# A change to a kernel

A Trainium2 kernel in raw Bass. Each change is traced through the code before it is run; then its result is given, and at the end why.

## The inputs

From the reference program:

~~~python
kernel_name = 'mk_prb_d1_jaxref_r8_197b30'
_drawn_inputs = setup_inputs
def setup_inputs(seed: int=0):
    np.random.seed(seed)
    _w = jnp.asarray
    def _L0_attn_setup():
        import jax, jax.numpy as jnp
        import numpy as np
        import math
        HIDDEN = 128
        HEADS = 16
        HEAD_DIM = HIDDEN // HEADS
        key = jax.random.key(seed)
        ks = jax.random.split(key, 7)
        B, S = (2, 256)
        scale = 1.0 / math.sqrt(HIDDEN)
        return {'x': jax.random.normal(ks[0], (B, S, HIDDEN), dtype=jnp.float32), 'Wq': jax.random.normal(ks[1], (HIDDEN, HIDDEN), dtype=jnp.float32) * scale, 'Wk': jax.random.normal(ks[2], (HIDDEN, HIDDEN), dtype=jnp.float32) * scale, 'Wv': jax.random.normal(ks[3], (HIDDEN, HIDDEN), dtype=jnp.float32) * scale, 'Wo': jax.random.normal(ks[4], (HIDDEN, HIDDEN), dtype=jnp.float32) * scale, 'quantum_phase': jax.random.normal(ks[5], (HEADS, HEAD_DIM), dtype=jnp.float32), 'quantum_amplitude': jnp.ones((HEADS, HEAD_DIM), dtype=jnp.float32)}
    _L0_attn_in = _L0_attn_setup()
    def _L0_ffn_setup():
        import jax, jax.numpy as jnp
        import numpy as np
        TOP_K = 2
        key = jax.random.key(seed)
        k1, k2, k3, k4 = jax.random.split(key, 4)
        B, S, H, F, E = (2, 256, 128, 352, 8)
        hidden_states = jax.random.normal(k1, (B, S, H), dtype=jnp.float32)
        wqkv = jax.random.normal(k2, (3 * E, H), dtype=jnp.float32) * 0.02
        w1 = jax.random.normal(k3, (E, 2 * F, H), dtype=jnp.float32) * 0.02
        w2 = jax.random.normal(k4, (E, H, F), dtype=jnp.float32) * 0.02
        return {'hidden_states': hidden_states, 'wqkv': wqkv, 'w1': w1, 'w2': w2}
    _L0_ffn_in = _L0_ffn_setup()
    _d = {'L0_attn_x': _L0_attn_in['x'], 'L0_attn_Wq': _L0_attn_in['Wq'], 'L0_attn_Wk': _L0_attn_in['Wk'], 'L0_attn_Wv': _L0_attn_in['Wv'], 'L0_attn_Wo': _L0_attn_in['Wo'], 'L0_attn_quantum_phase': _L0_attn_in['quantum_phase'], 'L0_attn_quantum_amplitude': _L0_attn_in['quantum_amplitude'], 'L0_ffn_wqkv': _L0_ffn_in['wqkv'], 'L0_ffn_w1': _L0_ffn_in['w1'], 'L0_ffn_w2': _L0_ffn_in['w2']}
    _x0 = _d['L0_attn_x']
    _d['L0_attn_x'] = jax.random.normal(jax.random.fold_in(jax.random.key(seed), 1), (1, 2048, 128), dtype=_x0.dtype)
    del _x0
    return _d
def setup_inputs(seed=0):
    import zlib
    import numpy as np
    out = dict(_drawn_inputs(seed))
    spreads = {'L0_attn_quantum_amplitude': (1.0, 0.6)}
    factors = {'L0_attn_Wq': 3.564,
     'L0_attn_Wk': 3.18,
     'L0_attn_quantum_phase': 3.175,
     'L0_ffn_wqkv': 8.0,
     'L0_ffn_w1': 8.0,
     'L0_ffn_w2': 8.0}
    for name, (base, spread) in spreads.items():
        noise = np.random.default_rng([zlib.crc32(name.encode()), seed]).standard_normal(out[name].shape)
        drawn = base * np.exp(spread * noise) if base else spread * noise
        out[name] = jnp.asarray(drawn.astype(out[name].dtype))
    for name, factor in factors.items():
        out[name] = (out[name] * factor).astype(out[name].dtype)
    return out
~~~

## The kernel

This version passes the check below. Parts that the changes do not touch are left out, as marked.

~~~python
from contextlib import ExitStack
import numpy as np
import concourse.bass as bass
from concourse import mybir
F32 = mybir.dt.float32
BF16 = mybir.dt.bfloat16
ALU = mybir.AluOpType
ACT = mybir.ActivationFunctionType
AX = mybir.AxisListType.X
P = 128
S = 2048
DM = 128
H = 16
D = 8
E = 8
F = 352
NT = S // P
CW = 512
NC = S // CW
FCH = [(0, 128), (128, 128), (256, 96)]
NF = len(FCH)
ROWS = 2 * D
KQ = 6 * ROWS
KS = KQ + 2
STEPS = NT
CREDIT = 2
TURNED = 1
ADDED = NC
ISQ8 = float(1.0 / np.sqrt(D))
TWO_PI = 2.0 * np.pi
PI_A = 6.28125
PI_B = float(np.float32(2.0 ** -20 * np.floor((TWO_PI - PI_A) * 2.0 ** 20)))
PI_C = float(TWO_PI - PI_A - PI_B)
ROUND = 12582912.0
PI_DOWN = 3.1415925
LOWEST = -3.0e38
EPS = 1e-5
SCORE_BANKS, O_BANK, T_BANK, M_BANK = 0, 4, 5, 6
LEAD = 12
def build(nc, x, Wq, Wk, Wv, Wo, phase, amp, wqkv, w1, w2, ident_in, desc_in, cs_in, out):
    scratch = nc.dram_tensor("qk_parts", [2, 3, H, ROWS, S], BF16, kind="Internal").ap()
    x_v = x.rearrange("a (t p) d -> p (a t) d", p=P)
    out_v = out.rearrange("a (t p) d -> p (a t) d", p=P)
    with ExitStack() as ctx:
        def sb(name, shape, dt):
            return ctx.enter_context(nc.sbuf_tensor(name, shape, dt))
        def sem(name):
            return ctx.enter_context(nc.semaphore(name))
        acc = sb("acc", [P, NT, DM], F32)
        xnT = sb("xnT", [P, S + 1], F32)
        big = sb("big", [P, 4, S], F32)
        rotated = [big[:, i, :] for i in range(4)]
        xn = big[:, 3, :].rearrange("p (t d) -> p t d", d=DM)
        probs = big[:, 0:2, :].rearrange("p a (b c n) -> p a b c n", b=2, c=2)
        attn = big[:, 2, :].rearrange("p (t d) -> p t d", d=DM)
        parts = sb("parts", [P, 4, 3, S], BF16)
        cs = sb("cs", [P, S], F32)
        ident = sb("ident", [P, P], F32)
        desc = sb("desc", [P, E], F32)
        wmat = sb("wmat", [P, 4, DM], F32)
        wo_mod = sb("wo_mod", [P, DM], F32)
        wqkv_sb = sb("wqkv_sb", [3 * E, DM], F32)
        wqkvT = sb("wqkvT", [P, 3 * E], F32)
        stats = sb("stats", [P, NT, 6], F32)
        mv = sb("mv", [P, NT, 2], F32)
        ve = sb("ve", [P, 4, NT], F32)
# ... lines 67 to 84 left out
        m4 = sb("m4", [P, NT, NC], F32)
# ... lines 86 to 92 left out
        ps = ctx.enter_context(nc.psum_tensor("ps", [P, 8, CW], F32))
        x_in = [sem(f"x_in{i}") for i in range(4)]
        ident_ld, const_ld, wmat_ld, phase_ld, cs_ld = (sem(n) for n in ("ident_ld", "const_ld", "wmat_ld", "phase_ld", "cs_ld"))
        w_ld = [sem(f"w_ld{i}") for i in range(2)]
        dve_step, var_ready, sd_ready, xn_ready = (sem(n) for n in ("dve_step", "var_ready", "sd_ready", "xn_ready"))
        xt_ps, xt_ready, wrap_ready = (sem(n) for n in ("xt_ps", "xt_ready", "wrap_ready"))
        ang_ready, sin_ready, mod_ready = (sem(n) for n in ("ang_ready", "sin_ready", "mod_ready"))
        wqkv_ps, wqkv_ready, mix_ps, mix_ready = (sem(n) for n in ("wqkv_ps", "wqkv_ready", "mix_ps", "mix_ready"))
        gexp_in, gexp_out, pw_ready = (sem(n) for n in ("gexp_in", "gexp_out", "pw_ready"))
        proj_ps, rot_ready, v_ps, v_ready, ones_ready = (sem(n) for n in ("proj_ps", "rot_ready", "v_ps", "v_ready", "ones_ready"))
        split_step, parts_ready, scratch_wr = (sem(n) for n in ("split_step", "parts_ready", "scratch_wr"))
        tr_ready, wT_ready = sem("tr_ready"), sem("wT_ready")
        a_ready, g_ready, silu_ready, hid_ready, y_ready, y_added = (
            sem(n) for n in ("a_ready", "g_ready", "silu_ready", "hid_ready", "y_ready", "y_added"))
        aug_ld, score_ready, exp_done, pv_done, vh_ready = (
            sem(n) for n in ("aug_ld", "score_ready", "exp_done", "pv_done", "vh_ready"))
        m_ready, m_reduced, mx_ready, mxT_ready, shift_hi, shift_ready, shift_ld = (
            sem(n) for n in ("m_ready", "m_reduced", "mx_ready", "mxT_ready", "shift_hi", "shift_ready", "shift_ld"))
        o_copied, ot_ready, half_ready, sum_ready, rden_ready, attn_ready = (
            sem(n) for n in ("o_copied", "ot_ready", "half_ready", "sum_ready", "rden_ready", "attn_ready"))
        at_ps, at_ready, fin_ps, fin_ready, out_wr, wo_ready = (
            sem(n) for n in ("at_ps", "at_ready", "fin_ps", "fin_ready", "out_wr", "wo_ready"))
        block = ctx.enter_context(nc.Block())
        def head_steps():
            first = [(0, s) for s in range(3)]
            def body(h0, last):
                steps = [(h0, 0, s) for s in range(3, STEPS)] + [(h0 + 1, 1, s) for s in range(STEPS)]
                return steps if last else steps + [(h0 + 2, 0, s) for s in range(3)]
            return [(h, 0, s) for h, s in first], body
        first_steps, pair_steps = head_steps()
        def run_steps(eng, step):
            for h, par, s in first_steps:
                step(h, par, s, True, False)
            with eng.Fori(0, H // 2 - 1) as pr:
                for h, par, s in pair_steps(pr * 2, False):
                    step(h, par, s, False, False)
            for h, par, s in pair_steps(H - 2, True):
                step(h, par, s, False, h == H - 1)
        @block.sync
        def _(sp):
            for i in range(4):
                sp.dma_start(acc[:, 4 * i:4 * i + 4, :], x_v[:, 4 * i:4 * i + 4, :]).then_inc(x_in[i], 16)
            sp.dma_start(ident[:], ident_in).then_inc(ident_ld, 16)
            sp.dma_start(desc[:], desc_in).then_inc(const_ld, 16)
            sp.dma_start(wqkv_sb[:], wqkv).then_inc(const_ld, 16)
            for i, w in enumerate((Wq, Wk, Wv, Wo)):
                sp.dma_start(wmat[:, i, :], w).then_inc(wmat_ld, 16)
            for src, at in ((phase, 0), (amp, 1)):
                for g in range(2):
                    for half in range(2):
                        sp.dma_start(ang[64 * half:64 * half + 64, at, g:g + 1],
                                     src[8 * g:8 * g + 8, :].rearrange("h (d o) -> (h d) o", o=1)).then_inc(phase_ld, 16)
                sp.dma_start(ang[:, at, 2:3], src.rearrange("h (d o) -> (h d) o", o=1)).then_inc(phase_ld, 16)
            def load_expert(e, par):
                for b in range(2):
                    sp.dma_start(w1raw[:, par, NF * b:NF * b + 2, :],
                                 w1[e, F * b:F * b + 256, :].rearrange("(c p) h -> p c h", p=P)).then_inc(w_ld[par], 16)
                    sp.dma_start(w1raw[0:96, par, NF * b + 2, :], w1[e, F * b + 256:F * b + F, :]).then_inc(w_ld[par], 16)
                sp.dma_start(w2raw[:, par, :], w2[e]).then_inc(w_ld[par], 16)
            load_expert(0, 0)
            load_expert(1, 1)
            sp.dma_start(cs[:], cs_in).then_inc(cs_ld, 16)
            with sp.Fori(0, E // 2 - 1) as pr:
                for par in range(2):
# ... lines 157 to 167 left out
            def load_head(h, par):
                q_parts, k_parts = (0, 0, 0, 1, 1, 2), (0, 1, 2, 0, 1, 0)
                for buf, which, order in ((qa[par], 0, q_parts), (ka[par], 1, k_parts)):
                    for b, part in enumerate(order):
                        sp.dma_start(buf[ROWS * b:ROWS * b + ROWS, :], scratch[which, part, h, :, :]).then_inc(aug_ld, 16)
            def load_shift(h, par, half):
                sp.wait_ge(shift_ready, h * 2 + half + 1)
                for r in range(2):
                    sp.dma_start(qa[par][KQ + r:KQ + r + 1, 1024 * half:1024 * half + 1024].rearrange("o (t p) -> o t p", p=P),
                                 shift[:, r, :]).then_inc(shift_ld, 16)
            load_head(0, 0)
            load_shift(0, 0, 0)
            def step(h, par, s, first, last):
                if s == 0 and not last:
                    sp.wait_ge(score_ready, h * (2 * STEPS))
                    load_head(h + 1, 1 - par)
                if s == 5:
                    load_shift(h, par, 1)
                if s == 13 and not last:
                    load_shift(h + 1, 1 - par, 0)
            run_steps(sp, step)
            for q in range(4):
                sp.wait_ge(fin_ready, q + 1)
                sp.dma_start(out_v[:, 4 * q:4 * q + 4, :], acc[:, 4 * q:4 * q + 4, :]).then_inc(out_wr, 16)
            sp.wait_ge(out_wr, 4 * 16)
        @block.gpsimd
        def _(pool):
            nc.gpsimd.memset(vaug[:], 1.0).then_inc(ones_ready, 1)
            nc.gpsimd.memset(vh[:], 0.0).then_inc(ones_ready, 1)
            done = 0
            for i in range(4):
                pool.wait_ge(rot_ready, 4 * (i + 1))
                for part in range(3):
                    nc.gpsimd.tensor_copy(parts[:, i, part, :], rotated[i]).then_inc(split_step if part < 2 else parts_ready, 1)
                    if part < 2:
                        done += 1
                        pool.wait_ge(split_step, done)
                        nc.gpsimd.tensor_tensor(rotated[i], rotated[i], parts[:, i, part, :], ALU.subtract).then_inc(split_step, 1)
                        done += 1
                        pool.wait_ge(split_step, done)
            def head_values(h, par):
                nc.gpsimd.tensor_copy(vh[:, par, :, 0:D + 1], vaug[:, bass.ds(h, 1), :, :].rearrange("p o t d -> p (o t) d")).then_inc(vh_ready, 1)
            pool.wait_ge(v_ready, 4)
            pool.wait_ge(ones_ready, 4)
            head_values(0, 0)
            def step(h, par, s, first, last):
                if s == 1 and not last:
                    pool.wait_ge(pv_done, h * STEPS + CREDIT)
                    head_values(h + 1, 1 - par)
            run_steps(pool, step)
        @block.scalar
        def _(act):
            act.sem_inc(wT_ready, CREDIT)
            act.sem_inc(silu_ready, CREDIT)
            act.sem_inc(exp_done, CREDIT)
            act.wait_ge(var_ready, 1)
            nc.scalar.activation(ve[:, 1, :], ve[:, 0, :], ACT.Sqrt).then_inc(sd_ready, 1)
            act.wait_ge(ang_ready, 1)
            nc.scalar.activation(ang[:, 5, :], ang[:, 4, :], ACT.Sin, scale=0.5).then_inc(sin_ready, 1)
            act.wait_ge(wqkv_ps, 1)
            nc.scalar.copy(wqkvT[:], ps[:, 2, 0:3 * E]).then_inc(wqkv_ready, 1)
            for c in range(NC):
                act.wait_ge(xt_ps, c + 1)
                nc.scalar.copy(xnT[:, CW * c:CW * c + CW], ps[:, c % 2, :]).then_inc(xt_ready, 1)
            act.wait_ge(xt_ready, 1)
            nc.scalar.copy(xnT[:, S:S + 1], xnT[:, 0:1]).then_inc(wrap_ready, 1)
            act.wait_ge(ones_ready, 4)
            for q in range(4):
                act.wait_ge(v_ps, q + 1)
                nc.scalar.copy(vaug[:, :, 4 * q:4 * q + 4, 0:D],
                               ps[:, 6 + q % 2, :].rearrange("p (t h d) -> p h t d", t=4, h=H)).then_inc(v_ready, 1)
            def expert_weights(e, par):
                for b in range(NF):
                    act.wait_ge(tr_ready, e * NF + b + 1)
                    bank = 6 + (NF * par + b) % 2
                    if b < 2:
                        nc.scalar.copy(w1T[:, par, F * b:F * b + F], ps[:, bank, 0:F]).then_inc(wT_ready, 1)
                    else:
                        nc.scalar.copy(w2T[:, par, 0:2, :], ps[:, bank, 0:2 * DM].rearrange("p (c h) -> p c h", h=DM))
                        nc.scalar.copy(w2T[0:96, par, 2, :], ps[0:96, bank, 2 * DM:3 * DM]).then_inc(wT_ready, 1)
            expert_weights(0, 0)
            for r in range(2):
                act.wait_ge(gexp_in, r + 1)
                if r == 0:
                    nc.scalar.activation(pair[:], pair[:], ACT.Exp).then_inc(gexp_out, 1)
                else:
                    nc.scalar.activation(top[:, 5, :], top[:, 4, :], ACT.Exp).then_inc(gexp_out, 1)
            def expert(e, par, last):
                for k in range(NC * NF):
                    f = k % NF
                    n = e * (NC * NF) + k
                    rows = FCH[f][1]
                    act.wait_ge(a_ready, n + 1)
                    act.wait_ge(hid_ready, n - 1 + CREDIT)
                    nc.scalar.activation(silu[0:rows, k % 2, :], ps[0:rows, k % 2, :], ACT.Silu).then_inc(silu_ready, 1)
                if not last:
                    expert_weights(e + 1, 1 - par)
# ... lines 265 to 269 left out
            def copy_out(unit, steps_done):
                act.wait_ge(pv_done, steps_done + CREDIT)
                act.wait_ge(ot_ready, unit + TURNED)
                nc.scalar.copy(osb[:], ps[:, O_BANK, :]).then_inc(o_copied, 1)
            def step(h, par, s, first, last):
                g = h * STEPS + s
                for b in range(2):
                    act.wait_ge(score_ready, g * 2 + b + 1)
                    act.wait_ge(pv_done, g - 1 + CREDIT)
                    nc.scalar.activation(probs[:, s % 2, b, :, :], ps[:, 2 * b:2 * b + 2, :], ACT.Exp, scale=ISQ8).then_inc(exp_done, 1)
                if s == 0 and not first:
                    copy_out(h * 2 - 1, g)
                if s == 8:
                    copy_out(h * 2, g)
            run_steps(act, step)
            copy_out(2 * H - 1, H * STEPS)
            for q in range(4):
                act.wait_ge(at_ps, q + 1)
                nc.scalar.copy(attnT[:, CW * q:CW * q + CW], ps[:, q, :]).then_inc(at_ready, 1)
        @block.vector
        def _(dve):
            chain = [0]
            def then(ins):
                chain[0] += 1
                ins.then_inc(dve_step, 1)
                dve.wait_ge(dve_step, chain[0])
            dve.sem_inc(m_reduced, CREDIT)
            dve.sem_inc(sum_ready, TURNED)
            dve.sem_inc(attn_ready, TURNED)
            dve.sem_inc(hid_ready, CREDIT)
            dve.sem_inc(y_added, ADDED)
            for i in range(2):
                nc.vector.memset(ka[i][KQ:KS, :], 1.0).then_inc(ones_ready, 1)
            for t in range(NT):
                if t % 4 == 0:
                    dve.wait_ge(x_in[t // 4], 16)
                ins = nc.vector.bn_stats(stats[:, t, :], acc[:, t, :])
            then(ins)
            for t in range(NT):
                ins = nc.vector.bn_aggr(mv[:, t, :], stats[:, t, :])
            then(ins)
            nc.vector.tensor_scalar(ve[:, 0, :], mv[:, :, 1], EPS, None, ALU.add).then_inc(var_ready, 1)
            dve.wait_ge(sd_ready, 1)
            then(nc.vector.reciprocal(rstd[:], ve[:, 1, :]))
# ... lines 314 to 333 left out
            def over_j(ap):
                return ap.unsqueeze(3).to_broadcast([P, NT, E, E])
            def over_e(ap):
                return ap.unsqueeze(2).to_broadcast([P, NT, E, E])
            def by_token(ap):
                return ap.unsqueeze(2).to_broadcast([P, NT, E])
# ... lines 340 to 344 left out
            dve.wait_ge(gexp_out, 1)
            then(nc.vector.tensor_reduce(gate[:, 1, :, :], pair[:], AX, ALU.add))
            then(nc.vector.tensor_tensor(pair[:], pair[:], over_e(mix[:, :, 2 * E:3 * E]), ALU.mult))
            then(nc.vector.tensor_reduce(gate[:, 2, :, :], pair[:], AX, ALU.add))
            then(nc.vector.reciprocal(gate[:, 3, :, :], gate[:, 1, :, :]))
            then(nc.vector.tensor_tensor(gate[:, 4, :, :], gate[:, 2, :, :], gate[:, 3, :, :], ALU.mult))
            dve.wait_ge(const_ld, 2 * 16)
            order = desc[:].unsqueeze(1).to_broadcast([P, NT, E])
            for r, (logits, mask) in enumerate(((4, 5), (6, 7))):
                then(nc.vector.tensor_reduce(top[:, r, :], gate[:, logits, :, :], AX, ALU.max))
                then(nc.vector.tensor_tensor(gate[:, 0, :, :], gate[:, logits, :, :], by_token(top[:, r, :]), ALU.is_equal))
                then(nc.vector.tensor_tensor(gate[:, 1, :, :], gate[:, 0, :, :], order, ALU.mult))
                then(nc.vector.tensor_reduce(top[:, 2 + r, :], gate[:, 1, :, :], AX, ALU.max))
# ... lines 358 to 374 left out
            def add_output(e, c):
                n = e * NC + c
                dve.wait_ge(y_ready, n + 1 + CREDIT)
                dve.wait_ge(y_added, n - NC + 1 + ADDED)
                for k in range(4):
                    t = 4 * c + k
                    ins = nc.vector.scalar_tensor_tensor(acc[:, t, :], ps[:, 4 + c % 2, DM * k:DM * k + DM],
                                                         pw[:, bass.ds(e, 1), t:t + 1].rearrange("p o t -> p (o t)"),
                                                         acc[:, t, :], ALU.mult, ALU.add)
                ins.then_inc(y_added, 1)
            def expert(e):
                for c in range(NC):
                    for f in range(NF):
                        n = e * (NC * NF) + c * NF + f
                        k = c * NF + f
                        rows = FCH[f][1]
                        dve.wait_ge(silu_ready, n + 1 + CREDIT)
                        dve.wait_ge(g_ready, n + 1)
                        if f == 0:
                            dve.wait_ge(y_ready, e * NC + c - 1 + CREDIT)
                        nc.vector.tensor_tensor(hid[0:rows, c % 2, f, :], silu[0:rows, k % 2, :], ps[0:rows, 2 + k % 2, :],
                                                ALU.mult).then_inc(hid_ready, 1)
                        if f == 1 and c > 0:
                            add_output(e, c - 1)
                add_output(e, NC - 1)
            with dve.Fori(0, E // 2) as pr:
                for par in range(2):
                    expert(pr * 2 + par)
            def tile_max(h, i):
                for c in range(NC):
                    m = (h * NT + i) * NC + c
                    dve.wait_ge(m_ready, m + 1)
                    nc.vector.tensor_reduce(m4[:, i, c:c + 1], ps[:, M_BANK + c % 2, :], AX, ALU.max).then_inc(m_reduced, 1)
            def half_max(h, half):
                dve.wait_ge(m_reduced, (h * NT + 8 * half + 8) * NC + CREDIT)
                nc.vector.tensor_reduce(mx[:, half, :], m4[:, 8 * half:8 * half + 8, :], AX, ALU.max).then_inc(mx_ready, 1)
            def make_shift(h, half):
                n = h * 2 + half
                dve.wait_ge(mxT_ready, n + 1)
                dve.wait_ge(shift_ld, n * 32)
                nc.vector.tensor_scalar(shift[:, 0, :], ps[0:8, T_BANK, 0:P], -1.0, None, ALU.mult).then_inc(shift_hi, 1)
                dve.wait_ge(shift_hi, n + 1)
                nc.vector.scalar_tensor_tensor(shift[:, 1, :], ps[0:8, T_BANK, 0:P], -1.0, shift[:, 0, :],
                                               ALU.mult, ALU.subtract).then_inc(shift_ready, 1)
            def normalise(h, u):
                unit = h * 2 + u
                turned = ps[:, T_BANK, :].rearrange("p (b g d) -> p b g d", b=4, g=4)
                dve.wait_ge(ot_ready, unit + 1 + TURNED)
                dve.wait_ge(attn_ready, unit + TURNED)
                nc.vector.tensor_copy(half_sum[:], turned[:, :, 2:4, 0:D + 1]).then_inc(half_ready, 1)
                dve.wait_ge(half_ready, unit + 1)
                nc.vector.tensor_tensor(sums[:], turned[:, :, 0:2, 0:D + 1], half_sum[:], ALU.add).then_inc(sum_ready, 1)
                dve.wait_ge(sum_ready, unit + 1 + TURNED)
                nc.vector.reciprocal(rden[:], sums[:, :, :, D:D + 1]).then_inc(rden_ready, 1)
                dve.wait_ge(rden_ready, unit + 1)
                nc.vector.tensor_tensor(attn[:, 8 * u:8 * u + 8, bass.ds(h * D, D)].rearrange("p (c b) d -> p b c d", c=2),
                                        sums[:, :, :, 0:D], rden[:].to_broadcast([P, 4, 2, D]), ALU.mult).then_inc(attn_ready, 1)
            for i in range(LEAD):
                tile_max(0, i)
                if i == 7:
                    half_max(0, 0)
                if i == 9:
                    make_shift(0, 0)
            def step(h, par, s, first, last):
                if s < 4:
                    tile_max(h, s + LEAD)
                elif not last:
                    tile_max(h + 1, s - 4)
                if s == 3:
                    half_max(h, 1)
                if s == 11 and not last:
                    half_max(h + 1, 0)
                if s == 2 and not first:
                    normalise(h - 1, 1)
                if s == 10:
                    normalise(h, 0)
                if s == 5:
                    make_shift(h, 1)
                if s == 13 and not last:
                    make_shift(h + 1, 0)
            run_steps(dve, step)
            normalise(H - 1, 1)
            for q in range(4):
                dve.wait_ge(fin_ps, q + 1)
                nc.vector.tensor_tensor(acc[:, 4 * q:4 * q + 4, :], acc[:, 4 * q:4 * q + 4, :],
                                        ps[:, 4 + q, :].rearrange("p (t d) -> p t d", t=4), ALU.add).then_inc(fin_ready, 1)
        @block.tensor
        def _(pe):
            pe.sem_inc(y_ready, CREDIT)
            pe.sem_inc(pv_done, CREDIT)
            pe.sem_inc(ot_ready, TURNED)
            pe.wait_ge(ident_ld, 16)
            pe.wait_ge(const_ld, 2 * 16)
            nc.tensor.transpose(ps[:, 2, 0:3 * E], wqkv_sb[:], ident[0:3 * E, 0:3 * E]).then_inc(wqkv_ps, 1)
            for c in range(NC):
                if c >= 2:
                    pe.wait_ge(xt_ready, c - 1)
                for k in range(4):
                    pe.wait_ge(xn_ready, 4 * c + k + 1)
                    ins = nc.tensor.transpose(ps[:, c % 2, P * k:P * k + P], xn[:, 4 * c + k, :], ident[:])
                ins.then_inc(xt_ps, 1)
            pe.wait_ge(wqkv_ready, 1)
            pe.wait_ge(xt_ready, NC)
            for t in range(NT):
                ins = nc.tensor.matmul(ps[:, 3, 3 * E * t:3 * E * t + 3 * E], xnT[:, P * t:P * t + P], wqkvT[:], start=True, stop=True)
# ... lines 480 to 490 left out
            def expert_weights(e, par):
                pe.wait_ge(w_ld[par], (e - par) * 40 + 80)
                for b in range(NF):
                    bank = 6 + (NF * par + b) % 2
                    pe.wait_ge(wT_ready, e * NF + b - 1 + CREDIT)
                    for f, (f0, n) in enumerate(FCH):
                        if b < 2:
                            ins = nc.tensor.transpose(ps[:, bank, f0:f0 + n], w1raw[0:n, par, NF * b + f, :], ident[0:n, 0:n])
                        else:
                            ins = nc.tensor.transpose(ps[0:n, bank, DM * f:DM * f + DM], w2raw[:, par, f0:f0 + n], ident[:])
                    ins.then_inc(tr_ready, 1)
# ... lines 502 to 513 left out
            def expert_out(e, par, c):
                n = e * NC + c
                pe.wait_ge(hid_ready, n * NF + NF + CREDIT)
                pe.wait_ge(y_added, n - 1 + ADDED)
                for k in range(4):
                    for f, (f0, rows) in enumerate(FCH):
                        ins = nc.tensor.matmul(ps[:, 4 + c % 2, DM * k:DM * k + DM], hid[0:rows, c % 2, f, P * k:P * k + P],
                                               w2T[0:rows, par, f, :], start=f == 0, stop=f == NF - 1)
                ins.then_inc(y_ready, 1)
            def expert(e, par, last):
                pe.wait_ge(wT_ready, e * NF + NF + CREDIT)
                for c in range(NC):
                    for f, (f0, rows) in enumerate(FCH):
                        k = c * NF + f
                        n = e * (NC * NF) + k
                        pe.wait_ge(silu_ready, n - 1 + CREDIT)
                        pe.wait_ge(hid_ready, n - 1 + CREDIT)
                        for b, ready in ((0, a_ready), (1, g_ready)):
                            nc.tensor.matmul(ps[0:rows, 2 * b + k % 2, :], w1T[:, par, F * b + f0:F * b + f0 + rows],
                                             xnT[:, CW * c:CW * c + CW], start=True, stop=True).then_inc(ready, 1)
                        if f == 0 and c > 0:
                            expert_out(e, par, c - 1)
                if not last:
                    expert_weights(e + 1, 1 - par)
                expert_out(e, par, NC - 1)
            with pe.Fori(0, E // 2 - 1) as pr:
                for par in range(2):
                    expert(pr * 2 + par, par, False)
            expert(E - 2, 0, False)
            expert(E - 1, 1, True)
            pe.wait_ge(hid_ready, E * NC * NF + CREDIT)
            pe.wait_ge(y_added, E * NC + ADDED)
            def scores(h, par, s):
                g = h * STEPS + s
                u, k = s // 8, s % 8
                if k == 0:
                    pe.wait_ge(shift_ld, (h * 2 + u + 1) * 32)
                for b in range(2):
                    t = 2 * k + b
                    pe.wait_ge(exp_done, g * 2 + b - 1 + CREDIT)
                    for c in range(2):
                        col = CW * (2 * u + c)
                        ins = nc.tensor.matmul(ps[:, SCORE_BANKS + 2 * b + c, :], ka[par][:, P * t:P * t + P],
                                               qa[par][:, col:col + CW], start=True, stop=True)
                    ins.then_inc(score_ready, 1)
                    yield
            def max_scores(h, par, i):
                for c in range(NC):
                    m = (h * NT + i) * NC + c
                    pe.wait_ge(m_reduced, m - 1 + CREDIT)
                    nc.tensor.matmul(ps[:, M_BANK + c % 2, :], qa[par][0:KQ, P * i:P * i + P],
                                     ka[par][0:KQ, CW * c:CW * c + CW], start=True, stop=True).then_inc(m_ready, 1)
                    yield
            def weighted_values(h, par, s):
                g = h * STEPS + s
                u, k = s // 8, s % 8
                if s == 0:
                    pe.wait_ge(vh_ready, h + 1)
                if k == 0:
                    pe.wait_ge(o_copied, h * 2 + u)
                pe.wait_ge(exp_done, g * 2 + 2 + CREDIT)
                for b in range(2):
                    for c in range(2):
                        col = 32 * (2 * b + c)
                        ins = nc.tensor.matmul(ps[col:col + 32, O_BANK, :], vh[:, par, 2 * k + b, :], probs[:, s % 2, b, c, :],
                                               start=k == 0, stop=k == 7, tile_position=(0, col))
                ins.then_inc(pv_done, 1)
            def turn_max(h, half):
                pe.wait_ge(mx_ready, h * 2 + half + 1)
                if not (isinstance(h, int) and h == 0 and half == 0):
                    pe.wait_ge(sum_ready, h * 2 + half - 1 + TURNED)
                nc.tensor.transpose(ps[0:8, T_BANK, 0:P], mx[:, half, :], ident[:]).then_inc(mxT_ready, 1)
            def turn_out(h, u):
                unit = h * 2 + u
                pe.wait_ge(o_copied, unit + 1)
                pe.wait_ge(shift_ready, unit + 1)
                pe.wait_ge(sum_ready, unit + TURNED)
                for b in range(4):
                    ins = nc.tensor.transpose(ps[:, T_BANK, P * b:P * b + P], osb[:, P * b:P * b + P], ident[:])
                ins.then_inc(ot_ready, 1)
            def all_of(gen):
                for _ in gen:
                    pass
            pe.wait_ge(aug_ld, 12 * 16)
            pe.wait_ge(ones_ready, 4)
            for i in range(LEAD):
                all_of(max_scores(0, 0, i))
                if i == 8:
                    turn_max(0, 0)
            def step(h, par, s, first, last):
                if s == 4 and not last:
                    pe.wait_ge(aug_ld, h * 192 + 384)
                sc = scores(h, par, s)
                ms = max_scores(h, par, s + LEAD) if s < 4 else iter(()) if last else max_scores(h + 1, 1 - par, s - 4)
                next(sc)
                next(ms, None)
                next(sc)
                next(ms, None)
                if s > 0:
                    weighted_values(h, par, s - 1)
                elif not first:
                    weighted_values(h - 1, 1 - par, STEPS - 1)
                all_of(sc)
                all_of(ms)
                if s == 2 and not first:
                    turn_out(h - 1, 1)
                if s == 10:
                    turn_out(h, 0)
                if s == 5:
                    turn_max(h, 1)
                if s == 13 and not last:
                    turn_max(h + 1, 0)
            run_steps(pe, step)
            weighted_values(H - 1, 1, STEPS - 1)
            turn_out(H - 1, 1)
            pe.wait_ge(attn_ready, 2 * H + TURNED)
            pe.wait_ge(wo_ready, 1)
            for q in range(4):
                for k in range(4):
# ... lines 633 to 640 left out
_INS = ["L0_attn_x", "L0_attn_Wq", "L0_attn_Wk", "L0_attn_Wv", "L0_attn_Wo", "L0_attn_quantum_phase",
        "L0_attn_quantum_amplitude", "L0_ffn_wqkv", "L0_ffn_w1", "L0_ffn_w2"]
def kernel(**inputs):
    import concourse.bacc as _bacc
    from concourse.bass_utils import run_bass_kernel_spmd as _run
    angle = 2.0 * np.pi * np.arange(S, dtype=np.float64) / S
    rows = np.stack([np.cos(angle), np.sin(angle)]).astype(np.float32)
    shape_constants = {
        "identity": np.eye(P, dtype=np.float32),
        "descending": np.tile(np.arange(E, 0, -1, dtype=np.float32), (P, 1)),
        "cos_sin": np.repeat(rows, P // 2, axis=0),
    }
    nc = _bacc.Bacc("TRN2", target_bir_lowering=False, num_devices=1)
    arrays, args = {}, []
    for name in _INS:
        arrays[f"in_{name}"] = np.ascontiguousarray(inputs[name])
    arrays.update(shape_constants)
    for name, a in arrays.items():
        args.append(nc.dram_tensor(name, a.shape, mybir.dt.from_np(a.dtype), kind="ExternalInput").ap())
    out = nc.dram_tensor("out", (1, S, DM), F32, kind="ExternalOutput").ap()
# ... lines 661 to 664 left out
~~~

## The check

Each version is built for the chip and then run in the instruction-level simulator with its race detector on. The run must end, and the outputs must be finite and agree with the reference within bounds. A version can fail by a data race, a semaphore race, a deadlock, NaN or inf, wrong values, a read of memory that it has not written, or a refusal by the build. The simulator fills memory that was never written with NaN and refuses most reads of bytes that still belong to an earlier tile.

## Change 1, to the kernel above

~~~diff
--- before.py
+++ after.py
@@ -36,8 +36,11 @@
 LOWEST = -3.0e38
 EPS = 1e-5
 SCORE_BANKS, O_BANK, T_BANK, M_BANK = 0, 4, 5, 6
+SPAN, BELOW = 130.0, 62.0
+SQ8 = float(np.sqrt(D))
+SLACK = 1.02
 LEAD = 12
-def build(nc, x, Wq, Wk, Wv, Wo, phase, amp, wqkv, w1, w2, ident_in, desc_in, cs_in, out):
+def build(nc, x, Wq, Wk, Wv, Wo, phase, amp, wqkv, w1, w2, ident_in, desc_in, cs_in, sel_in, out):
     scratch = nc.dram_tensor("qk_parts", [2, 3, H, ROWS, S], BF16, kind="Internal").ap()
     x_v = x.rearrange("a (t p) d -> p (a t) d", p=P)
     out_v = out.rearrange("a (t p) d -> p (a t) d", p=P)
@@ -57,6 +60,17 @@
         cs = sb("cs", [P, S], F32)
         ident = sb("ident", [P, P], F32)
         desc = sb("desc", [P, E], F32)
+        sel = sb("sel", [P, 8], F32)
+        sel16 = sb("sel16", [P, 3, 8], BF16)
+        squares = [big[:, i, 0:S // 2].bitcast(BF16) for i in range(4)]
+        kmean = sb("kmean", [P, 2], F32)
+        ones = sb("ones", [P, P], F32)
+        knorm = sb("knorm", [P, 2, H], F32)
+        kdiag = sb("kdiag", [H, 2, H], F32)
+        bound = sb("bound", [P, 3, NT, H], F32)
+        use_max = sb("use_max", [P, H], F32)
+        flags = sb("flags", [1, H], mybir.dt.int32)
+        other = sb("other", [P, H, NT], F32)
         wmat = sb("wmat", [P, 4, DM], F32)
         wo_mod = sb("wo_mod", [P, DM], F32)
         wqkv_sb = sb("wqkv_sb", [3 * E, DM], F32)
@@ -99,8 +113,11 @@
         ang_ready, sin_ready, mod_ready = (sem(n) for n in ("ang_ready", "sin_ready", "mod_ready"))
         wqkv_ps, wqkv_ready, mix_ps, mix_ready = (sem(n) for n in ("wqkv_ps", "wqkv_ready", "mix_ps", "mix_ready"))
         gexp_in, gexp_out, pw_ready = (sem(n) for n in ("gexp_in", "gexp_out", "pw_ready"))
+        norm_parts, kmean_ready = sem("norm_parts"), sem("kmean_ready")
         proj_ps, rot_ready, v_ps, v_ready, ones_ready = (sem(n) for n in ("proj_ps", "rot_ready", "v_ps", "v_ready", "ones_ready"))
         split_step, parts_ready, scratch_wr = (sem(n) for n in ("split_step", "parts_ready", "scratch_wr"))
+        norms_ps, kmax_in, kmaxT_ps, kdiag_ready, kmax_ps, use_ready, use_ps, flags_ready = (
+            sem(n) for n in ("norms_ps", "kmax_in", "kmaxT_ps", "kdiag_ready", "kmax_ps", "use_ready", "use_ps", "flags_ready"))
         tr_ready, wT_ready = sem("tr_ready"), sem("wT_ready")
         a_ready, g_ready, silu_ready, hid_ready, y_ready, y_added = (
             sem(n) for n in ("a_ready", "g_ready", "silu_ready", "hid_ready", "y_ready", "y_added"))
@@ -113,27 +130,31 @@
         at_ps, at_ready, fin_ps, fin_ready, out_wr, wo_ready = (
             sem(n) for n in ("at_ps", "at_ready", "fin_ps", "fin_ready", "out_wr", "wo_ready"))
         block = ctx.enter_context(nc.Block())
-        def head_steps():
-            first = [(0, s) for s in range(3)]
-            def body(h0, last):
-                steps = [(h0, 0, s) for s in range(3, STEPS)] + [(h0 + 1, 1, s) for s in range(STEPS)]
-                return steps if last else steps + [(h0 + 2, 0, s) for s in range(3)]
-            return [(h, 0, s) for h, s in first], body
-        first_steps, pair_steps = head_steps()
+        def part_a(h, par):
+            return [(h, par, t) for t in range(NT - LEAD)]
+        def part_b(h, par):
+            return [(h, par, t) for t in range(NT - LEAD, STEPS)]
+        def run_heads(eng, run):
+            run("a", part_a(0, 0), True, False)
+            with eng.Fori(0, H // 2 - 1) as pr:
+                for par in range(2):
+                    run("b", part_b(pr * 2 + par, par), False, False)
+                    run("a", part_a(pr * 2 + par + 1, 1 - par), False, False)
+            run("b", part_b(H - 2, 0), False, False)
+            run("a", part_a(H - 1, 1), False, True)
+            run("b", part_b(H - 1, 1), False, True)
         def run_steps(eng, step):
-            for h, par, s in first_steps:
-                step(h, par, s, True, False)
-            with eng.Fori(0, H // 2 - 1) as pr:
-                for h, par, s in pair_steps(pr * 2, False):
-                    step(h, par, s, False, False)
-            for h, par, s in pair_steps(H - 2, True):
-                step(h, par, s, False, h == H - 1)
+            def run(part, steps, first, last):
+                for h, par, t in steps:
+                    step(h, par, t, first, last)
+            run_heads(eng, run)
         @block.sync
         def _(sp):
             for i in range(4):
                 sp.dma_start(acc[:, 4 * i:4 * i + 4, :], x_v[:, 4 * i:4 * i + 4, :]).then_inc(x_in[i], 16)
             sp.dma_start(ident[:], ident_in).then_inc(ident_ld, 16)
             sp.dma_start(desc[:], desc_in).then_inc(const_ld, 16)
+            sp.dma_start(sel[:], sel_in).then_inc(const_ld, 16)
             sp.dma_start(wqkv_sb[:], wqkv).then_inc(const_ld, 16)
             for i, w in enumerate((Wq, Wk, Wv, Wo)):
                 sp.dma_start(wmat[:, i, :], w).then_inc(wmat_ld, 16)
@@ -194,21 +215,27 @@
         def _(pool):
             nc.gpsimd.memset(vaug[:], 1.0).then_inc(ones_ready, 1)
             nc.gpsimd.memset(vh[:], 0.0).then_inc(ones_ready, 1)
+            pool.wait_ge(const_ld, 3 * 16)
+            nc.gpsimd.tensor_copy(sel16[:, 0, :], sel[:]).then_inc(norm_parts, 1)
             done = 0
             for i in range(4):
                 pool.wait_ge(rot_ready, 4 * (i + 1))
                 for part in range(3):
                     nc.gpsimd.tensor_copy(parts[:, i, part, :], rotated[i]).then_inc(split_step if part < 2 else parts_ready, 1)
+                    if part == 2:
+                        pool.wait_ge(parts_ready, i + 1)
                     if part < 2:
                         done += 1
                         pool.wait_ge(split_step, done)
                         nc.gpsimd.tensor_tensor(rotated[i], rotated[i], parts[:, i, part, :], ALU.subtract).then_inc(split_step, 1)
                         done += 1
                         pool.wait_ge(split_step, done)
+                hi = parts[:, i, 0, :]
+                nc.gpsimd.tensor_tensor(squares[i], hi, hi, ALU.mult).then_inc(norm_parts, 1)
             def head_values(h, par):
                 nc.gpsimd.tensor_copy(vh[:, par, :, 0:D + 1], vaug[:, bass.ds(h, 1), :, :].rearrange("p o t d -> p (o t) d")).then_inc(vh_ready, 1)
             pool.wait_ge(v_ready, 4)
-            pool.wait_ge(ones_ready, 4)
+            pool.wait_ge(ones_ready, 5)
             head_values(0, 0)
             def step(h, par, s, first, last):
                 if s == 1 and not last:
@@ -231,7 +258,7 @@
                 nc.scalar.copy(xnT[:, CW * c:CW * c + CW], ps[:, c % 2, :]).then_inc(xt_ready, 1)
             act.wait_ge(xt_ready, 1)
             nc.scalar.copy(xnT[:, S:S + 1], xnT[:, 0:1]).then_inc(wrap_ready, 1)
-            act.wait_ge(ones_ready, 4)
+            act.wait_ge(ones_ready, 5)
             for q in range(4):
                 act.wait_ge(v_ps, q + 1)
                 nc.scalar.copy(vaug[:, :, 4 * q:4 * q + 4, 0:D],
@@ -298,6 +325,7 @@
             dve.sem_inc(attn_ready, TURNED)
             dve.sem_inc(hid_ready, CREDIT)
             dve.sem_inc(y_added, ADDED)
+            nc.vector.memset(ones[:], 1.0).then_inc(ones_ready, 1)
             for i in range(2):
                 nc.vector.memset(ka[i][KQ:KS, :], 1.0).then_inc(ones_ready, 1)
             for t in range(NT):
@@ -348,7 +376,7 @@
             then(nc.vector.tensor_reduce(gate[:, 2, :, :], pair[:], AX, ALU.add))
             then(nc.vector.reciprocal(gate[:, 3, :, :], gate[:, 1, :, :]))
             then(nc.vector.tensor_tensor(gate[:, 4, :, :], gate[:, 2, :, :], gate[:, 3, :, :], ALU.mult))
-            dve.wait_ge(const_ld, 2 * 16)
+            dve.wait_ge(const_ld, 3 * 16)
             order = desc[:].unsqueeze(1).to_broadcast([P, NT, E])
             for r, (logits, mask) in enumerate(((4, 5), (6, 7))):
                 then(nc.vector.tensor_reduce(top[:, r, :], gate[:, logits, :, :], AX, ALU.max))
@@ -397,9 +425,33 @@
                         if f == 1 and c > 0:
                             add_output(e, c - 1)
                 add_output(e, NC - 1)
-            with dve.Fori(0, E // 2) as pr:
+            with dve.Fori(0, E // 2 - 1) as pr:
                 for par in range(2):
                     expert(pr * 2 + par)
+            dve.wait_ge(norm_parts, 5)
+            for g in range(2):
+                then(nc.vector.tensor_reduce(kmean[:, g:g + 1], parts[:, 2 * g + 1, 0, :], AX, ALU.add))
+                nc.vector.tensor_scalar(sel16[:, 1 + g, :], sel[:], kmean[:, g:g + 1], 1.0 / S, ALU.mult, ALU.mult).then_inc(kmean_ready, 1)
+            dve.wait_ge(norms_ps, 1)
+            q_norm = ps[:, 7, 0:NT * H].rearrange("p (t h) -> p t h", t=NT)
+            k_norm = ps[:, 7, NT * H:2 * NT * H].rearrange("p (t h) -> p h t", t=NT)
+            mean = ps[:, 6, 0:NT * H].rearrange("p (t h) -> p t h", t=NT)
+            then(nc.vector.tensor_scalar(bound[:, 0, :, :], mean, SPAN * SQ8, 0.0, ALU.add, ALU.max))
+            then(nc.vector.tensor_scalar(other[:].rearrange("p h t -> p t h"), mean, BELOW * SQ8, None, ALU.add))
+            nc.vector.tensor_reduce(knorm[:, 0, :], k_norm, AX, ALU.max).then_inc(kmax_in, 1)
+            dve.wait_ge(kmaxT_ps, 1)
+            then(nc.vector.tensor_reduce(kdiag[:, 1, 0:1], ps[0:H, 6, 256:256 + P], AX, ALU.max))
+            nc.vector.tensor_scalar(kdiag[:, 0, :], ident[0:H, 0:H], kdiag[:, 1, 0:1], SLACK * SLACK, ALU.mult, ALU.mult).then_inc(kdiag_ready, 1)
+            then(nc.vector.tensor_tensor(bound[:, 1, :, :], bound[:, 0, :, :], bound[:, 0, :, :], ALU.mult))
+            dve.wait_ge(kmax_ps, 1)
+            then(nc.vector.tensor_copy(knorm[:, 1, :], ps[:, 6, 384:384 + H]))
+            then(nc.vector.tensor_tensor(bound[:, 2, :, :], q_norm, knorm[:, 1, :].unsqueeze(1).to_broadcast([P, NT, H]), ALU.mult))
+            then(nc.vector.tensor_tensor(bound[:, 0, :, :], bound[:, 2, :, :], bound[:, 1, :, :], ALU.is_gt))
+            nc.vector.tensor_reduce(use_max[:], bound[:, 0, :, :].rearrange("p t h -> p h t"), AX, ALU.max).then_inc(use_ready, 1)
+            dve.wait_ge(use_ps, 1)
+            nc.vector.tensor_copy(flags[:], ps[0:1, 6, 400:400 + H]).then_inc(flags_ready, 1)
+            for e in range(E - 2, E):
+                expert(e)
             def tile_max(h, i):
                 for c in range(NC):
                     m = (h * NT + i) * NC + c
@@ -429,16 +481,24 @@
                 dve.wait_ge(rden_ready, unit + 1)
                 nc.vector.tensor_tensor(attn[:, 8 * u:8 * u + 8, bass.ds(h * D, D)].rearrange("p (c b) d -> p b c d", c=2),
                                         sums[:, :, :, 0:D], rden[:].to_broadcast([P, 4, 2, D]), ALU.mult).then_inc(attn_ready, 1)
-            for i in range(LEAD):
-                tile_max(0, i)
-                if i == 7:
-                    half_max(0, 0)
-                if i == 9:
-                    make_shift(0, 0)
-            def step(h, par, s, first, last):
-                if s < 4:
+            def no_max(h, i0, n):
+                if not (isinstance(h, int) and h == 0):
+                    dve.wait_ge(mx_ready, h * 2)
+                nc.vector.tensor_copy(m4[:, i0:i0 + n, :], other[:, bass.ds(h, 1), i0:i0 + n].rearrange("p o t -> p (o t)")
+                                      .unsqueeze(2).to_broadcast([P, n, NC])).then_inc(m_reduced, n * NC)
+            dve.wait_ge(flags_ready, 1)
+            need = dve.value_load(flags[0:1, 0:1], min_val=0, max_val=P)
+            with dve.If(need != 0):
+                for i in range(LEAD):
+                    tile_max(0, i)
+            with dve.Else():
+                no_max(0, 0, LEAD)
+            half_max(0, 0)
+            make_shift(0, 0)
+            def step(h, par, s, first, last, with_max):
+                if with_max and s < 4:
                     tile_max(h, s + LEAD)
-                elif not last:
+                elif with_max:
                     tile_max(h + 1, s - 4)
                 if s == 3:
                     half_max(h, 1)
@@ -452,7 +512,26 @@
                     make_shift(h, 1)
                 if s == 13 and not last:
                     make_shift(h + 1, 0)
-            run_steps(dve, step)
+            flag = [need]
+            def run(part, steps, first, last):
+                h = steps[0][0]
+                if part == "b" and not last:
+                    flag[0] = dve.value_load(flags[0:1, bass.ds(h + 1, 1)], min_val=0, max_val=P)
+                if part == "b" and last:
+                    for h, par, t in steps:
+                        step(h, par, t, first, last, False)
+                    return
+                with dve.If(flag[0] != 0):
+                    for h, par, t in steps:
+                        step(h, par, t, first, last, True)
+                with dve.Else():
+                    if part == "a":
+                        no_max(h, LEAD, NT - LEAD)
+                    else:
+                        no_max(h + 1, 0, LEAD)
+                    for h, par, t in steps:
+                        step(h, par, t, first, last, False)
+            run_heads(dve, run)
             normalise(H - 1, 1)
             for q in range(4):
                 dve.wait_ge(fin_ps, q + 1)
@@ -464,7 +543,7 @@
             pe.sem_inc(pv_done, CREDIT)
             pe.sem_inc(ot_ready, TURNED)
             pe.wait_ge(ident_ld, 16)
-            pe.wait_ge(const_ld, 2 * 16)
+            pe.wait_ge(const_ld, 3 * 16)
             nc.tensor.transpose(ps[:, 2, 0:3 * E], wqkv_sb[:], ident[0:3 * E, 0:3 * E]).then_inc(wqkv_ps, 1)
             for c in range(NC):
                 if c >= 2:
@@ -539,11 +618,29 @@
             with pe.Fori(0, E // 2 - 1) as pr:
                 for par in range(2):
                     expert(pr * 2 + par, par, False)
+            pe.wait_ge(wT_ready, (E - 1) * NF + CREDIT)
+            pe.wait_ge(norm_parts, 5)
+            pe.wait_ge(kmean_ready, 2)
+            for t in range(NT):
+                for i in range(4):
+                    at = (i % 2) * NT * H + t * H + (i // 2) * 8
+                    nc.tensor.matmul(ps[:, 7, at:at + 8], squares[i][:, P * t:P * t + P], sel16[:, 0, :], start=True, stop=True)
+                for g in range(2):
+                    at = t * H + g * 8
+                    ins = nc.tensor.matmul(ps[:, 6, at:at + 8], parts[:, 2 * g, 0, P * t:P * t + P], sel16[:, 1 + g, :], start=True, stop=True)
+            ins.then_inc(norms_ps, 1)
+            pe.wait_ge(kmax_in, 1)
+            nc.tensor.transpose(ps[0:H, 6, 256:256 + P], knorm[:, 0, :], ident[:]).then_inc(kmaxT_ps, 1)
+            pe.wait_ge(kdiag_ready, 1)
+            nc.tensor.matmul(ps[:, 6, 384:384 + H], ones[0:H, :], kdiag[:, 0, :], start=True, stop=True).then_inc(kmax_ps, 1)
+            pe.wait_ge(use_ready, 1)
+            nc.tensor.matmul(ps[0:1, 6, 400:400 + H], ones[:, 0:1], use_max[:], start=True, stop=True).then_inc(use_ps, 1)
+            pe.wait_ge(flags_ready, 1)
             expert(E - 2, 0, False)
             expert(E - 1, 1, True)
             pe.wait_ge(hid_ready, E * NC * NF + CREDIT)
             pe.wait_ge(y_added, E * NC + ADDED)
-            def scores(h, par, s):
+            def scores(h, par, s, skipped):
                 g = h * STEPS + s
                 u, k = s // 8, s % 8
                 if k == 0:
@@ -555,6 +652,8 @@
                         col = CW * (2 * u + c)
                         ins = nc.tensor.matmul(ps[:, SCORE_BANKS + 2 * b + c, :], ka[par][:, P * t:P * t + P],
                                                qa[par][:, col:col + CW], start=True, stop=True)
+                        if skipped and b == 0 and c == 0:
+                            ins.then_inc(m_ready, skipped)
                     ins.then_inc(score_ready, 1)
                     yield
             def max_scores(h, par, i):
@@ -595,16 +694,21 @@
                 for _ in gen:
                     pass
             pe.wait_ge(aug_ld, 12 * 16)
-            pe.wait_ge(ones_ready, 4)
-            for i in range(LEAD):
-                all_of(max_scores(0, 0, i))
-                if i == 8:
-                    turn_max(0, 0)
-            def step(h, par, s, first, last):
+            pe.wait_ge(ones_ready, 5)
+            need = pe.value_load(flags[0:1, 0:1], min_val=0, max_val=P)
+            with pe.If(need != 0):
+                for i in range(LEAD):
+                    all_of(max_scores(0, 0, i))
+            with pe.Else():
+                pe.sem_inc(m_ready, LEAD * NC)
+            turn_max(0, 0)
+            def step(h, par, s, first, last, with_max, skipped=0):
                 if s == 4 and not last:
                     pe.wait_ge(aug_ld, h * 192 + 384)
-                sc = scores(h, par, s)
-                ms = max_scores(h, par, s + LEAD) if s < 4 else iter(()) if last else max_scores(h + 1, 1 - par, s - 4)
+                sc = scores(h, par, s, skipped)
+                ms = iter(())
+                if with_max:
+                    ms = max_scores(h, par, s + LEAD) if s < 4 else max_scores(h + 1, 1 - par, s - 4)
                 next(sc)
                 next(ms, None)
                 next(sc)
@@ -623,7 +727,22 @@
                     turn_max(h, 1)
                 if s == 13 and not last:
                     turn_max(h + 1, 0)
-            run_steps(pe, step)
+            flag = [need]
+            def run(part, steps, first, last):
+                h = steps[0][0]
+                if part == "b" and not last:
+                    flag[0] = pe.value_load(flags[0:1, bass.ds(h + 1, 1)], min_val=0, max_val=P)
+                if part == "b" and last:
+                    for h, par, t in steps:
+                        step(h, par, t, first, last, False)
+                    return
+                with pe.If(flag[0] != 0):
+                    for h, par, t in steps:
+                        step(h, par, t, first, last, True)
+                with pe.Else():
+                    for n, (h, par, t) in enumerate(steps):
+                        step(h, par, t, first, last, False, len(steps) * NC if n == 0 else 0)
+            run_heads(pe, run)
             weighted_values(H - 1, 1, STEPS - 1)
             turn_out(H - 1, 1)
             pe.wait_ge(attn_ready, 2 * H + TURNED)
@@ -649,6 +768,7 @@
         "identity": np.eye(P, dtype=np.float32),
         "descending": np.tile(np.arange(E, 0, -1, dtype=np.float32), (P, 1)),
         "cos_sin": np.repeat(rows, P // 2, axis=0),
+        "head_of_row": np.tile(np.repeat(np.eye(8, dtype=np.float32), D, axis=0), (2, 1)),
     }
     nc = _bacc.Bacc("TRN2", target_bir_lowering=False, num_devices=1)
     arrays, args = {}, []
~~~

### Trace

1. Hunks in diff order.
- Constants `SPAN`, `BELOW`, `SQ8`, `SLACK`; `build` gains `sel_in`.
- New SBUF: `sel`, `sel16`, `kmean`, `ones`, `knorm`, `kdiag`, `bound`, `use_max`, `flags`, `other`; `squares[i]` is a BF16 view of `big[:, i, 0:1024]`.
- Semaphores `norm_parts`, `kmean_ready`, `norms_ps`, `kmax_in`, `kmaxT_ps`, `kdiag_ready`, `kmax_ps`, `use_ready`, `use_ps`, `flags_ready`.
- `run_steps` is rebuilt over parts a (s 0..3) and b (s 4..15).
- SP loads `sel` on `const_ld`, whose waits rise to 48.
- Pool writes `sel16[:, 0]` and the squares; `ones_ready` waits rise to 5.
- Vector: `ones` memset; expert loop 4 trips to 3; the norm block; experts 6 and 7 static; `no_max`; If/Else around the steps.
- PE: norm matmuls in banks 6 and 7; `m_ready` raised by `skipped`; If/Else.
- Host: `head_of_row`.

2. Counts on shared semaphores. `const_ld` has three DMAs (`desc`, `sel`, `wqkv_sb`), 48 in all. The printed waits by pool, vector and PE are all `3 * 16`, so no wait sits at a partial sum. `ones_ready` gets 2 from pool, 1 from `ones`, 2 from `ka`: 5, which pool, scalar and PE await. Both totals match.

3. Does `squares[i]` overwrite `rotated[i]` while it is still read? The last reader is the part-2 `tensor_copy`, which increments `parts_ready`; `pool.wait_ge(parts_ready, i + 1)` precedes the square. The other operand, `parts[:, i, 0, :]`, was awaited through `split_step`. The Trainium skill's GPSIMD page warns that consecutive Pool instructions are no barrier between cores; here waits stand in between, and every access stays on its own partitions. The view is 1024 fp32 = 2048 BF16, the width of `hi`. It is sound.

4. Who later overwrites the squares? `probs` (big 0 and 1) is written by scalar after `score_ready`, raised by PE matmuls that follow the norm matmuls; that PSUM page says matmuls complete in program order. `attn` (big 2) is written by vector, which waited `norms_ps`. Closed.

5. Norm inputs. `norm_parts` reaches 1 + 4 = 5. Vector waits 5, then reduces `parts[:, 1, 0]` and `parts[:, 3, 0]` into fp32 `kmean`, chained by `then`, and writes `sel16[:, 1]` and `[:, 2]`, with `kmean_ready` = 2. PE waits both. `sel` reached vector through the `const_ld` 48 wait. The `chain` counter stays static, because `expert` inside the Fori never calls `then`. That rotated slots are ordered q, k, q, k lies in left-out lines; the printed `ang` layout (64 rows per half, 8 heads per group) agrees with `head_of_row`.

6. Are banks 6 and 7 free for the norms? They last held the expert-6 weight transposes, issued within `expert(5)`. `pe.wait_ge(wT_ready, (E - 1) * NF + CREDIT)` is 23 = 7*3 + 2, so all the scalar copies of expert 6 are done. Expert 7's transposes come only inside `expert(6)`, after `flags_ready`. Bank 7 columns: t=15, i=3 gives 256+240+8 = 504, to 512. Bank 6: means 0..256, transpose 256..384, 384..400, 400..416. Every matmul has start and stop, so cleared written-bits lose no sum.

7. Bank collisions in the handshake. Vector reads bank 6 (`mean`, twice, each chained) and bank 7 (`k_norm`), then raises `kmax_in`; only then does PE write bank 6. The `kdiag[:, 1, 0:1]` reduce is chained before `kdiag_ready`; PE then writes 384..400 while vector works on `bound` in SBUF. `knorm[:, 1]` is copied after `kmax_ps` and chained before `use_ready`. PE writes 400..416, vector copies after `use_ps`, PE waits `flags_ready`. Strict alternation leaves no overlap.

8. Operand legality. No vector instruction takes two PSUM inputs: `q_norm` pairs with SBUF `knorm`. `ident` is read by vector with no own wait; `kmaxT_ps` comes from a PE that waited `ident_ld`. `ones` is memset on vector long before `kdiag_ready`, on a FIFO engine. Transpose shapes are [128,16] to [16,128]; `ones[0:16]` by `kdiag[16,16]` gives [128,16]. `flags` is at most 128, within `max_val=P`.

9. Does this placement deadlock? Vector reaches the block after `add_output(5, 3)`, needing PE's `expert_out(5, 3)`, issued before PE's new waits. Scalar's expert-6 copies lie in its trip for expert 5. Everything feeding the block comes earlier, so it advances.

10. Step partition. Order is a(0); b(0), a(1), b(1), a(2) ... a(14); then b(14), a(15), b(15). Each (h, s) appears once. `last` is true for both parts of head 15 only. `first` now also covers s=3, but its tests are at s=0 and s=2. SP, pool and scalar keep the former order.

11. Flags. Part b of h loads `flags[h+1]`; the following part a of h+1 uses that value. Vector and PE read the same word, each after `flags_ready`, so they choose the same branch. b(15) runs with no max.

12. `m_ready` and `m_reduced` under a skip. Head 0: PE adds 48, vector's `no_max(0, 0, 12)` adds 48; part a adds 16 and 16; total 64. `len(steps) * NC` is 48 for b and 16 for a. Middle trip, head 5 skipped and head 6 not: at the first tile of 6, m = 384; PE waits `m_reduced` 385, and vector already has 384 + 2. Vector waits `m_ready` 385, which PE's first real matmul gives after 384. `half_max(5, 0)` waits 354; the jump leaves 370. An instruction raising a semaphore by 48 or 16 instead of 1: the Trainium skill's summary says compute semaphores go by 1, though a sequencer rise of 2 or 4 is in the code. This is a remaining doubt over the builder. The `m_ready` matmul is the c=0 one and `score_ready` sits on c=1, so no instruction carries two rises.

13. Could `no_max` overwrite `m4` before it is read? At b(h) it writes tiles 0..11; `half_max(h, 1)` reads 8..15, and the wait is `mx_ready` 2(h+1), which that very read raises at s=3. At a(h) it writes 12..15, with wait 2h from `half_max(h-1, 1)`. Head 0 part a: `half_max(0, 0)` reads only 0..7. The answer is no. `mx` reuse is held by `make_shift` waiting `mxT_ready` for the previous contents.

14. Skip branch, other waits. `aug_ld` at s=4 is in both branches; `turn_max`, `turn_out`, `normalise` and `make_shift` too. The head-0 `turn_max` and `make_shift` move together behind all 12 tiles, so neither waits on later work of the other.

15. Values. Without a max the shift is mean + 62√8; a head is skipped only if 1.04·|q|²·max|k|² ≤ (mean + 130√8)², so exponents stay at or below about 68, and since some score reaches the mean, the sum is at least about exp(-62) = 1e-27. Rounding of the BF16 mean moves exponents by a few units at most. fp32 holds both ends. A negative mean + span is clipped to 0 and sends the head to the max path.

16. Space grows by about 5 KiB per partition (`bound` 3072, `other` 1024, `ones` 512, small ones); the total cannot be formed with lines left out.

17. Weighing. No race, cycle or unwritten read was found. The riskiest new access is `no_max` writing `m4`, closed by `dve.wait_ge(mx_ready, h * 2)`. Remaining risk: the large increments, the space total and unseen lines. The forecast is a pass.

Verdict before the run: it passes the check (chance of passing: 77 in 100).

### Result

The version passed the check.

## Why change 1 passed

A near version failed with a data race:

~~~text
PsumBankConflict: PSUM bank conflict (core 0): PE WRITE(ps) and the earlier DVE READ(ps) both use PSUM bank 6, partitions 0-31, and nothing orders them: the earlier instruction is DVE instruction #286 and engine PE is only synchronized with DVE instructions through #285.
Prior Instruction I-2060 : DVE TensorScalarPtr out=[dt.float32@bound_set:[[768, 128], [1, 256]]] in=[dt.float32@ps_set+3072:[[4096, 128], [1, 256]], 367.6955262170047, 0] op0=AluOpType.add reverse0=False op1=AluOpType.max reverse1=False apply_transpose=False is_tensor_scalar_addr=False is_scalar_tensor_tensor=False is_tensor_tensor_scan=False negate_second_output=False  update:S[dve_step]++1
[cut]
~~~

From that version to this one:

~~~diff
--- before.py
+++ after.py
@@ -437,9 +437,10 @@
             k_norm = ps[:, 7, NT * H:2 * NT * H].rearrange("p (t h) -> p h t", t=NT)
             mean = ps[:, 6, 0:NT * H].rearrange("p (t h) -> p t h", t=NT)
+            then(nc.vector.tensor_scalar(bound[:, 0, :, :], mean, SPAN * SQ8, 0.0, ALU.add, ALU.max))
+            then(nc.vector.tensor_scalar(other[:].rearrange("p h t -> p t h"), mean, BELOW * SQ8, None, ALU.add))
             nc.vector.tensor_reduce(knorm[:, 0, :], k_norm, AX, ALU.max).then_inc(kmax_in, 1)
             dve.wait_ge(kmaxT_ps, 1)
             then(nc.vector.tensor_reduce(kdiag[:, 1, 0:1], ps[0:H, 6, 256:256 + P], AX, ALU.max))
             nc.vector.tensor_scalar(kdiag[:, 0, :], ident[0:H, 0:H], kdiag[:, 1, 0:1], SLACK * SLACK, ALU.mult, ALU.mult).then_inc(kdiag_ready, 1)
-            then(nc.vector.tensor_scalar(bound[:, 0, :, :], mean, SPAN * SQ8, 0.0, ALU.add, ALU.max))
             then(nc.vector.tensor_tensor(bound[:, 1, :, :], bound[:, 0, :, :], bound[:, 0, :, :], ALU.mult))
             dve.wait_ge(kmax_ps, 1)
@@ -448,5 +449,4 @@
             then(nc.vector.tensor_tensor(bound[:, 0, :, :], bound[:, 2, :, :], bound[:, 1, :, :], ALU.is_gt))
             nc.vector.tensor_reduce(use_max[:], bound[:, 0, :, :].rearrange("p t h -> p h t"), AX, ALU.max).then_inc(use_ready, 1)
-            then(nc.vector.tensor_scalar(other[:].rearrange("p h t -> p t h"), mean, BELOW * SQ8, None, ALU.add))
             dve.wait_ge(use_ps, 1)
             nc.vector.tensor_copy(flags[:], ps[0:1, 6, 400:400 + H]).then_inc(flags_ready, 1)
~~~

The place where it could most easily have broken is PSUM bank 6, which carries the means in columns 0 to 256 and then takes three more PE writes at 256, 384 and 400. Disjoint columns do not help: the message counts by bank and partitions, and the PSUM page likewise tells authors to guard by bank × quadrant.

The passing version performs both `mean` reads, into `bound[:, 0, :, :]` and `other`, each inside `then(...)`, before the reduce that does `.then_inc(kmax_in, 1)`. PE waits `kmax_in` before its next bank 6 write. From there the two engines alternate through `kmaxT_ps`, `kdiag_ready`, `kmax_ps`, `use_ready` and `use_ps`.

The near version read `mean` for `bound` just after the instruction that raises `kdiag_ready`. Its message names that read: output `bound_set`, constant 367.6955, which is 130·√8, as DVE #286, with PE synchronized only through #285. The #285 is likely the `kdiag_ready` instruction, and the PE write likely the `ones` by `kdiag` matmul at 384; the message prints neither. Its `then` made only vector wait on `dve_step`, not PE.

The near version's `other` read, placed after `use_ready`, was equally open to the 400 matmul; no message shows that pair.

On a chip. No chip run of this version is shown, and a pass in the simulator leaves that open.

The trace in hindsight. The forecast was right. Step 7 decided it: both chained `mean` reads precede `kmax_in`, and every later bank 6 access alternates. The trace ranked `m4` as the riskiest access, while the near run shows bank 6 was the tighter place; step 7 had closed it. The pass settles, for the builder, step 12's rises of 48 and 16 and step 16's space doubt; whether the simulated run took a skip branch, and so performed those rises, is not shown. Step 5's slot order rested on left-out lines, step 9's scalar expert loop partly so, and step 16's total could not be formed.

To carry over. When a PE and vector handshake reuses one PSUM bank for several small results, check that every vector read of that bank comes before the increment that releases PE's next write there, even at other columns.
